# A change to a kernel

A Trainium2 kernel in raw Bass. Each change is traced through the code before it is run; then its result is given, and at the end why.

## The inputs

From the reference program:

~~~python
kernel_name = 'mk_adj_resnorm_d1_adj_r2_861b0e'
_drawn_inputs = setup_inputs
def setup_inputs(seed: int=0):
    np.random.seed(seed)
    _w = jnp.asarray
    def _rec_inputs():
        import jax
        import jax.numpy as jnp
        _gk = jax.random.key(seed)
        x = 7.22e-05 + 1 * jax.random.normal(jax.random.fold_in(_gk, 1), (64, 128, 256), jnp.float32)
        _a = jax.random.bernoulli(jax.random.fold_in(_gk, 2), 0.0625, (64, 128, 128))
        _a = jnp.logical_or(_a, jnp.swapaxes(_a, -1, -2))
        _a = jnp.logical_or(_a, jnp.eye(128, dtype=bool))
        _af = _a.astype(jnp.float32)
        _af = _af * jax.random.uniform(jax.random.fold_in(_gk, 3), (64, 128, 128), jnp.float32, 0.05, 1)
        adj = _af
        return (x, adj)
    x, adj = _rec_inputs()
    def _L0_gnn_setup():
        import jax, jax.numpy as jnp
        import numpy as np
        EPS_LN = 1e-05
        def hypergraph_conv(x, adj, W, b):
            N, C, _ = adj.shape
            H = (adj != 0).astype(x.dtype)
            w = adj.reshape(N, -1)[:, :C]
            xw = jnp.einsum('ncd,hd->nch', x, W)
            Dn = jnp.einsum('nce,ne->nc', H, w)
            Dn = jnp.where(Dn > 0, 1.0 / Dn, 0.0)
            Be = H.sum(axis=1)
            Be = jnp.where(Be > 0, 1.0 / Be, 0.0)
            m = Be[:, :, None] * jnp.einsum('nce,nch->neh', H, xw)
            out = Dn[:, :, None] * jnp.einsum('nce,neh->nch', H, m)
            return out + b
        def layer_norm(x, g, b):
            mu = jnp.mean(x, axis=-1, keepdims=True)
            var = jnp.var(x, axis=-1, keepdims=True)
            return (x - mu) * jax.lax.rsqrt(var + EPS_LN) * g + b
        key = jax.random.key(seed)
        ks = jax.random.split(key, 4)
        N, C, Din, Dh, Dout = (16, 512, 256, 512, 256)
        x = jax.random.normal(ks[0], (N, C, Din), dtype=jnp.float32)
        adj = jax.random.uniform(ks[1], (N, C, C), dtype=jnp.float32, minval=0.1, maxval=1.0)
        W1 = jax.random.normal(ks[2], (Dh, Din), dtype=jnp.float32) * (1.0 / np.sqrt(Din))
        b1 = jnp.zeros((Dh,), dtype=jnp.float32)
        gamma = jnp.ones((Dh,), dtype=jnp.float32)
        beta = jnp.zeros((Dh,), dtype=jnp.float32)
        W2 = jax.random.normal(ks[3], (Dout, Dh), dtype=jnp.float32) * (1.0 / np.sqrt(Dh))
        b2 = jnp.zeros((Dout,), dtype=jnp.float32)
        return {'x': x, 'adj': adj, 'W1': W1, 'b1': b1, 'gamma': gamma, 'beta': beta, 'W2': W2, 'b2': b2}
    _L0_gnn_all = _L0_gnn_setup()
    _L0_gnn_in = {k: v for k, v in _L0_gnn_all.items() if k in ('W1', 'b1', 'gamma', 'beta', 'W2', 'b2')}
    del _L0_gnn_all
    return {'x': x, 'adj': adj, 'L0_gnn_W1': _L0_gnn_in['W1'], 'L0_gnn_b1': _L0_gnn_in['b1'], 'L0_gnn_gamma': _L0_gnn_in['gamma'], 'L0_gnn_beta': _L0_gnn_in['beta'], 'L0_gnn_W2': _L0_gnn_in['W2'], 'L0_gnn_b2': _L0_gnn_in['b2']}
def setup_inputs(seed=0):
    import zlib
    import numpy as np
    out = dict(_drawn_inputs(seed))
    spreads = {'L0_gnn_b1': (0.0, 0.1),
     'L0_gnn_gamma': (1.0, 0.2),
     'L0_gnn_beta': (0.0, 0.1),
     'L0_gnn_b2': (0.0, 0.342)}
    factors = {}
    for name, (base, spread) in spreads.items():
        noise = np.random.default_rng([zlib.crc32(name.encode()), seed]).standard_normal(out[name].shape)
        drawn = base * np.exp(spread * noise) if base else spread * noise
        out[name] = jnp.asarray(drawn.astype(out[name].dtype))
    for name, factor in factors.items():
        out[name] = (out[name] * factor).astype(out[name].dtype)
    return out
~~~

## The kernel

This version passes the check below. Parts that the changes do not touch are left out, as marked.

~~~python
from contextlib import ExitStack
import concourse.bass as bass
from concourse import mybir
ALU = mybir.AluOpType
ACT = mybir.ActivationFunctionType
F32 = mybir.dt.float32
F32R = mybir.dt.float32r
BF16 = mybir.dt.bfloat16
P = 128
# ... lines 10 to 17 stand in the diff
    HID = W1.shape[0]
    DOUT = W2.shape[0]
    KD, KH = DIN // P, HID // P
    G = N // PER
    assert C == P and DIN == DOUT == 2 * P and HID == BANK and G >= 6
    W2COLS = DOUT + 2
# ... lines 24 to 27 left out
    with ExitStack() as ctx:
        def sb(name, shape, dt=F32):
            return ctx.enter_context(nc.sbuf_tensor(name, shape, dt))
        def sem(name):
            return ctx.enter_context(nc.semaphore(name))
        ident = sb("ident", [P, P])
# ... lines 34 to 39 stand in the diff
        w2_raw = sb("w2_raw", [P, KD, HID])
        vec_rows = sb("vec_rows", [KH, P])
        vec = sb("vec", [P, KH])
        w1_hi = sb("w1_hi", [P, KD, HID], F32R)
        w1_lo = sb("w1_lo", [P, KD, HID], F32R)
        gamma_b = sb("gamma_b", [P, HID])
        beta_b = sb("beta_b", [P, HID])
        w2_g = sb("w2_g", [P, KD, HID])
# ... lines 48 to 51 left out
        w2_hi = sb("w2_hi", [P, KH, W2COLS], F32R)
        w2_lo = sb("w2_lo", [P, KH, DOUT], F32R)
# ... lines 54 to 70 left out
        at_sb = sb("at_sb", [P, 3, PER, P])
# ... lines 72 to 74 left out
        r_hi = sb("r_hi", [P, 2, KH, PER * P], F32R)
        r_lo = sb("r_lo", [P, 2, KH, PER * P], F32R)
# ... lines 77 to 83 left out
        g_sb = sb("g_sb", [P, PER, DOUT])
# ... lines 85 to 92 left out
        bank_s = ctx.enter_context(nc.psum_tensor("bank_s", [P, 2, BANK], F32))
        bank_v = ctx.enter_context(nc.psum_tensor("bank_v", [P, 2, BANK], F32))
        bank_g = ctx.enter_context(nc.psum_tensor("bank_g", [P, PER, BANK], F32))
        bank_h, bank_q = bank_s[:, 0], bank_s[:, 1]
        bank_h_bf = bank_h.bitcast(BF16)
        s_parts = bank_s[:, :, 0:2 * HCOLS].rearrange("p b (n e) -> p b n e", n=2)
        last_z = [bank[:, 0:DOUT] for bank in (bank_v[:, 0], bank_v[:, 1], bank_h, bank_q)]
        MEAN = DOUT
        ON_PE = 3
        turned_a = bank_q
        d_rows = nc.dram_tensor("d_rows", [G, P, PER], F32, kind="Internal").ap()
        turned_q = bank_g[:, PER - 1]
        w2_turned_in = bank_g[:, 2:4].rearrange("p b (k o) -> p (b k) o", k=2)
        weights_in = [sem(f"weights_in{n}") for n in range(4)]
        edges_in, edges_turned, edges_ready = sem("edges_in"), sem("edges_turned"), sem("edges_ready")
        adj_in = [sem(f"adj_in{n}") for n in range(3)]
        first_adj, first_h, first_turned, first_ht = sem("first_adj"), sem("first_h"), sem("first_turned"), sem("first_ht")
        first_b, first_htb, first_s, first_d = sem("first_b"), sem("first_htb"), sem("first_s"), sem("first_d")
# ... lines 111 to 116 stand in the diff
        w2_high_in, gamma_in, beta_in = sem("w2_high_in"), sem("gamma_in"), sem("beta_in")
        w2_scaled, w2_step, w2_mean_ready = sem("w2_scaled"), sem("w2_step"), sem("w2_mean_ready")
        w2_centred, w2_turned, w2_hi_ready, w2_ready = sem("w2_centred"), sem("w2_turned"), sem("w2_hi_ready"), sem("w2_ready")
        beta_scaled, c2_step, c2_mean_ready = sem("beta_scaled"), sem("c2_step"), sem("c2_mean_ready")
        diag_ready, c2_made, c2_ready = sem("diag_ready"), sem("c2_made"), sem("c2_ready")
        h_ready, h_turned, ht_ready = sem("h_ready"), sem("h_turned"), sem("ht_ready")
        h_dma_turned = sem("h_dma_turned")
        d_stored, d_row_in = sem("d_stored"), [sem("d_row_even"), sem("d_row_odd")]
        b_step, b_ready, htb_ready, wcol_ready = sem("b_step"), sem("b_ready"), sem("htb_ready"), sem("wcol_ready")
        s_made, degree_step, d_ready = sem("s_made"), sem("degree_step"), sem("d_ready")
        a_ready, a_turned, at_ready = sem("a_ready"), sem("a_turned"), sem("at_ready")
        u_made, u_hi_ready, u_lo_ready = sem("u_made"), sem("u_hi_ready"), sem("u_lo_ready")
        v_made, relu_ready, sq_ready = sem("v_made"), sem("relu_ready"), sem("sq_ready")
        r_hi_ready, r_lo_ready, pairs_ready = sem("r_hi_ready"), sem("r_lo_ready"), sem("pairs_ready")
        q_ready, q_turned, q_summed = sem("q_ready"), sem("q_turned"), sem("q_summed")
        g_made, stat1_step, var1_ready, rstd1_ready = sem("g_made"), sem("stat1_step"), sem("var1_ready"), sem("rstd1_ready")
        g_ready, y_made, xb_ready, z_ready = sem("g_ready"), sem("y_made"), sem("xb_ready"), sem("z_ready")
        stats_ready, mean2_ready = sem("stats_ready"), sem("mean2_ready")
# ... lines 135 to 140 stand in the diff
            return slice(n * P, (n + 1) * P)
        def graphs(half):
            return slice(0, PER) if half is None else slice(half * (PER // 2), (half + 1) * (PER // 2))
        def each(half):
            return range(PER)[graphs(half)]
# ... lines 146 to 151 stand in the diff
        @block.sync
        def _(sp):
# ... lines 154 to 162 left out
            def turn_h(j):
                sp.wait_ge(h_ready, j + 1)
                if j > ON_PE:
                    sp.wait_ge(h_dma_turned, 16 * (j - ON_PE))
                if j >= ON_PE + 2:
                    sp.wait_ge(ht_ready, j - 1)
                sp.dma_start_transpose(turned_h[:, j % 2], h_sb[:, j % 2].rearrange("p n c -> p (n c)")).then_inc(
                    h_dma_turned, 16)
# ... lines 171 to 224 left out
        def _(pe):
            def turn_h(j):
                pe.wait_ge(h_ready, j + 1)
                if j == 1:
                    pe.wait_ge(at_ready, 1)
                elif j == 2:
                    pe.wait_ge(a_ready, 2)
                for n in range(PER):
                    mm = pe.transpose(bank_h_bf[:, graph(n)], h_sb[:, j % 2, n], ident_b[:, :])
                mm.then_inc(h_turned, 1)
            def make_s(j, half=None):
                if half != 1:
                    pe.wait_ge(htb_ready, j + 1)
                    pe.wait_ge(wcol_ready, j + 1)
                    pe.wait_ge(a_ready, min(j, ON_PE))
                    pe.wait_ge(at_ready, j)
                for n in each(half):
                    mm = pe.matmul(s_parts[:, n // 2, n % 2], ht_sb[:, j % 2, n], htb_sb[:, j % 2, n],
                                   start=True, stop=True)
                if half != 0:
                    mm.then_inc(s_made, 1)
            def turn_a(j):
                pe.wait_ge(a_ready, j + 1)
                for n in range(PER):
                    mm = pe.transpose(turned_a[:, graph(n)], a_sb[:, n], ident[:, :])
                mm.then_inc(a_turned, 1)
# ... lines 251 to 276 left out
            def make_g(i, n):
                if n == PER - 1:
                    pe.wait_ge(q_summed, 2 * i + 2)
                for k in range(KH):
# ... lines 281 to 284 left out
                    pe.matmul(bank_g[:, n, 0:DOUT], r_hi[:, i % 2, k, graph(n)], w2_lo[:, k], start=False, stop=False,
                              skip_group_check=True)
                for k in range(KH):
                    if n == 0:
                        pe.wait_ge(r_lo_ready, i * KH + (k + 1))
                    mm = pe.matmul(bank_g[:, n, 0:W2COLS], r_lo[:, i % 2, k, graph(n)], w2_hi[:, k], start=False,
                                   stop=(k == KH - 1))
                if n % 2:
                    mm.then_inc(g_made, 1)
# ... lines 294 to 309 stand in the diff
                pe.wait_ge(g_ready, i * 2)
                for n in range(PER):
                    mm = pe.transpose(turned_q[:, graph(n)], q_sb[:, graph(n)], ident[:, :])
                mm.then_inc(q_turned, 1)
            def make_y(i, half):
                pe.wait_ge(g_ready, i * 2 + (half + 1))
                if i < LAST - 2:
                    pe.wait_ge(relu_ready, (i + 1) * KH + 3 + half)
                elif i == LAST - 2:
                    pe.wait_ge(at_ready, G)
                else:
                    pe.wait_ge(z_ready, 2 * (i - 1) + half + 1)
                for n in each(half):
# ... lines 323 to 337 stand in the diff
                    mm = pe.transpose(bank_v[:, c, graph(k)], w1_raw[:, k, graph(c)], ident[:, :])
                mm.then_inc(w1_turned, 1)
            def turn_w2(c):
                pe.wait_ge(w2_centred, c + 1)
                pe.wait_ge(ht_ready, 1)
                for k in range(KH):
                    mm = pe.transpose(w2_turned_in[:, k, graph(c)], w2_g[:, c, graph(k)], ident[:, :])
                mm.then_inc(w2_turned, 1)
            def turn_first_h(half):
                pe.wait_ge(h_ready if half else first_h, 1)
                for n in each(half):
                    mm = pe.transpose(bank_g[:, 2 + half].bitcast(BF16)[:, graph(n)], h_sb[:, 0, n], ident_b[:, :])
                mm.then_inc(h_turned if half else first_turned, 1)
            def make_first_s(half):
                pe.wait_ge(htb_ready if half else first_htb, 1)
                pe.wait_ge(wcol_ready, 1)
                for n in each(half):
                    mm = pe.matmul(s_parts[:, half, n % 2], ht_sb[:, 0, n], htb_sb[:, 0, n], start=True, stop=True)
                mm.then_inc(s_made if half else first_s, 1)
            def turn_first_a(half):
                pe.wait_ge(a_ready if half else first_a, 1)
                for n in each(half):
                    mm = pe.transpose(bank_s[:, half, graph(n % 2)], a_sb[:, n], ident[:, :])
# ... lines 361 to 375 left out
            def make_first_v():
                def add(k, c, w, u, first=False, last=False):
                    return pe.matmul(bank_v[:, k], w[:, c, graph(k)], u[:, c], start=first, stop=last,
                                     skip_group_check=True)
# ... lines 380 to 388 left out
                for k in range(2):
                    add(k, 1, w1_hi, u_hi)
                    add(k, 1, w1_lo, u_hi)
                    pe.wait_ge(u_lo_ready, KD)
                    add(k, 1, w1_hi, u_lo, last=True).then_inc(v_made, 1)
            def make_c2():
                pe.wait_ge(diag_ready, KD)
                pe.wait_ge(at_ready, 2)
# ... lines 397 to 411 stand in the diff
            turn_first_a(0)
            turn_w1(1)
            pe.wait_ge(weights_in[0], 16)
            pe.transpose(bank_g[:, 1, 0:KH], vec_rows[:, :], ident[0:KH, 0:KH]).then_inc(vec_turned, 1)
            turn_first_a(1)
            make_first_u()
# ... lines 418 to 425 stand in the diff
            for i in range(G):
                if i == LAST:
                    add_last_xb(0)
                if i:
# ... lines 430 to 451 stand in the diff
                    make_y(i, 0)
                make_g(i, 3)
# ... lines 454 to 460 stand in the diff
                    turn_a(2)
                if i and i + 3 < G:
                    make_s(i + 3, 0)
                if i < LAST - 1:
                    make_y(i, 0)
                make_y(i, 1)
                if i + 3 < G:
# ... lines 468 to 485 stand in the diff
            def read_ht(j):
                if j < ON_PE:
                    act.wait_ge(h_turned, j + 1)
                else:
                    act.wait_ge(h_dma_turned, 16 * (j - ON_PE + 1))
                act.wait_ge(b_ready, j)
                if j >= 2:
                    act.wait_ge(s_made, j - 1)
                for n in range(PER):
                    source = bank_h_bf[:, graph(n)] if j < ON_PE else turned_h[:, j % 2, n]
                    ins = nc.scalar.activation(ht_sb[:, j % 2, n], source, ACT.Copy,
                                               accum_out=members[:, n:n + 1])
                ins.then_inc(ht_ready, 1)
            def make_htb(j):
                act.wait_ge(b_ready, j + 1)
                if j >= 2:
                    act.wait_ge(s_made, j - 1)
                for n in range(PER):
                    ins = nc.scalar.activation(htb_sb[:, j % 2, n, 0:P], ht_sb[:, j % 2, n], ACT.Copy,
                                               scale=binv[:, 1, n:n + 1])
                ins.then_inc(htb_ready, 1)
# ... lines 507 to 517 left out
            def split_u(j):
                for c in range(KD):
                    act.wait_ge(u_made, j * KD + (c + 1))
                    nc.scalar.activation(u_hi[:, c], (bank_v if j else bank_g)[:, c], ACT.Copy).then_inc(u_hi_ready, 1)
            def read_first_ht(half):
                act.wait_ge(h_turned if half else first_turned, 1)
                for n in each(half):
                    ins = nc.scalar.activation(ht_sb[:, 0, n], bank_g[:, 2 + half].bitcast(BF16)[:, graph(n)], ACT.Copy,
                                               accum_out=members[:, n:n + 1])
                ins.then_inc(ht_ready if half else first_ht, 1)
# ... lines 528 to 533 stand in the diff
                                     ACT.Copy).then_inc(at_ready if half else first_at, 1)
            def relu(i, k):
                act.wait_ge(v_made, i * KH + (k + 1))
                if i:
                    act.wait_ge(r_lo_ready, (i - 1) * KH + (k + 1))
                nc.scalar.activation(r_sb[:, k], bank_v[:, k % 2], ACT.Relu,
                                     bias=vec[:, k:k + 1]).then_inc(relu_ready, 1)
            def square(i, k):
                act.wait_ge(relu_ready, i * KH + (k + 1))
                if i:
# ... lines 544 to 550 stand in the diff
                if half:
# ... lines 552 to 557 stand in the diff
                    act.wait_ge(var1_ready, i * 2)
                for n in range(PER):
                    ins = nc.scalar.activation(scratch[:, n], turned_q[:, graph(n)], ACT.Copy, scale=1.0 / HID,
                                               accum_out=sum_sq[:, n:n + 1])
                    if n % 2:
                        ins.then_inc(q_summed, 1)
            def normalise_last():
                act.wait_ge(stored[1], landed(LAST - 2, 2))
                for part, graphs_done in enumerate((each(0), [2])):
                    act.wait_ge(last_shift2_ready, part + 1)
                    for n in graphs_done:
                        ins = nc.scalar.activation(z_sb[:, 1, n], last_z[n], ACT.Identity,
                                                   bias=last_shift2[:, n:n + 1], scale=rstd2[:, 1, n:n + 1])
                    ins.then_inc(last_out_ready[part], 1)
                act.wait_ge(last_out_ready[1], 1)
                act.dma_start(out_dram[:, LAST * PER + 2:LAST * PER + 3], z_sb[:, 1, 2:3]).then_inc(stored[1], 16)
            act.dma_start(edge_rows[:, :], adj[:, 0, :]).then_inc(edges_in, 16)
            act.dma_start(vec_rows[:, :], b1.rearrange("(k p) -> k p", p=P)).then_inc(weights_in[0], 16)
# ... lines 576 to 590 stand in the diff
            split_w1(1)
            split_u(0)
            read_ht(1)
            act.wait_ge(vec_ready, 1)
            relu(0, 0)
# ... lines 596 to 638 stand in the diff
                if i == 0:
                    read_at(2)
                square(i + 1, 3)
                if i:
                    normalise(i - 1, 1)
                if i + 2 < G:
                    split_u(i + 2)
        @block.vector
        def _(dve):
            def make_h(j):
                dve.wait_ge(adj_in[j % 3], landed(j, 3))
                if 2 <= j < ON_PE + 2:
                    dve.wait_ge(h_turned, j - 1)
                elif j >= ON_PE + 2:
                    dve.wait_ge(h_dma_turned, 16 * (j - 2 - ON_PE + 1))
                nc.vector.tensor_scalar(h_sb[:, j % 2], adj_sb[:, j % 3], 0.0, None,
                                        ALU.not_equal).then_inc(h_ready, 1)
# ... lines 656 to 668 left out
            def make_b(j):
                dve.wait_ge(ht_ready, j + 1)
                nc.vector.tensor_scalar(binv[:, 0], members[:, :], 1.0, None, ALU.max).then_inc(b_step, 1)
                dve.wait_ge(b_step, j + 1)
                dve.wait_ge(htb_ready, j)
                nc.vector.reciprocal(binv[:, 1], binv[:, 0]).then_inc(b_ready, 1)
# ... lines 675 to 702 left out
            def split_r(i, k):
                dve.wait_ge(r_hi_ready, i * KH + (k + 1))
                if i >= 2:
                    dve.wait_ge(g_made, (i - 1) * 2)
                nc.vector.tensor_tensor(r_lo[:, i % 2, k], r_sb[:, k], r_hi[:, i % 2, k].bitcast(F32),
                                        ALU.subtract).then_inc(r_lo_ready, 1)
# ... lines 709 to 717 left out
            def add_squares(i):
                for pair in range(2):
                    add_pair(i, pair)
                add_pairs(i)
            def make_z(i, half):
# ... lines 723 to 728 left out
                nc.vector.scalar_tensor_tensor(out=z_sb[:, i % 2, pair].rearrange("p n d -> p (n d)"),
                                               in0=xb_sb[:, i % 2, pair].rearrange("p n d -> p (n d)"),
                                               scalar=2.0, in1=y_bank(i, half), op0=ALU.mult,
                                               op1=ALU.add).then_inc(z_ready, 1)
            def take_stats2(i, half):
                dve.wait_ge(z_ready, i * 2 + (half + 1))
                for n in each(half):
# ... lines 736 to 744 stand in the diff
                    ins = nc.vector.bn_aggr(mv_sb[:, last, n], bn_sb[:, n])
                ins.then_inc(mean2_ready, 1)
                dve.wait_ge(mean2_ready, done + 1)
                nc.vector.tensor_scalar(mean2[:, last, part], mv_sb[:, last, part, 0], -1.0, None, ALU.mult)
                nc.vector.tensor_scalar(var2[:, last, part], mv_sb[:, last, part, 1], EPS, None,
                                        ALU.add).then_inc(var2_ready, 1)
            def centre_w2(c):
                dve.wait_ge(w2_scaled, c + 1)
                nc.vector.bn_stats(w2_bn[:, 0, c], w2_g[:, c]).then_inc(w2_step, 1)
                dve.wait_ge(w2_step, c + 1)
                nc.vector.bn_aggr(w2_mv[:, 0, c], w2_bn[:, 0, c]).then_inc(w2_mean_ready, 1)
# ... lines 756 to 765 stand in the diff
                dve.wait_ge(c2_step, c + 1)
                nc.vector.bn_aggr(w2_mv[:, 1, c], w2_bn[:, 1, c]).then_inc(c2_mean_ready, 1)
                dve.wait_ge(c2_mean_ready, c + 1)
                nc.vector.tensor_scalar(c2_diag[:, c], ident[:, :], w2_mv[:, 1, c, 0:1], float(HID), ALU.mult,
                                        ALU.mult).then_inc(diag_ready, 1)
            def read_c2():
                dve.wait_ge(c2_made, 1)
                nc.vector.tensor_copy(c2[:, :], bank_q[:, 0:DOUT]).then_inc(c2_ready, 1)
# ... lines 774 to 777 left out
            def make_first_htb(half):
                part = graphs(half)
# ... lines 780 to 798 left out
            def split_w1(c):
                dve.wait_ge(w1_hi_ready, c + 1)
                nc.vector.tensor_tensor(w1_lo[:, c], bank_v[:, c], w1_hi[:, c].bitcast(F32),
                                        ALU.subtract).then_inc(w1_ready, 1)
            def make_at(j, half):
# ... lines 804 to 807 left out
                ins = nc.vector.tensor_tensor(at_sb[:, j % 3, graphs(half)], s_parts[:, half, :, 0:P],
                                              d_row[:, j % 2].rearrange("p (c n) -> p n c", n=PER)[:, graphs(half)],
# ... lines 810 to 815 stand in the diff
            make_first_htb(1)
# ... lines 817 to 819 left out
            for n in each(1):
                ins = nc.vector.tensor_scalar(a_sb[:, n], s_parts[:, 1, n % 2, 0:P], dinv[:, 0, n:n + 1], None, ALU.mult)
            ins.then_inc(a_ready, 1)
            split_w1(0)
# ... lines 824 to 853 stand in the diff
                    take_stats2(i - 1, 0)
                    take_stats2(i - 1, 1)
# ... lines 856 to 862 stand in the diff
                if i == LAST - 1:
                    make_z(i, 0)
                    take_stats2(i, 0)
# ... lines 866 to 874 stand in the diff
                    make_z(i, 0)
# ... lines 876 to 878 left out
                    split_r(i + 1, 2)
                    split_r(i + 1, 3)
                else:
                    split_r(i + 1, 2)
# ... lines 883 to 888 left out
            def make_last_var1(n):
                dve.wait_ge(last_g_made if n == 2 else g_made, 1 if n == 2 else G * 2)
                dve.wait_ge(q_summed, G * 2)
                nc.vector.scalar_tensor_tensor(out=stat1[:, 0, n:n + 1], in0=bank_g[:, n, MEAN:MEAN + 1],
                                               scalar=bank_g[:, n, MEAN + 1:MEAN + 2], in1=sum_sq[:, n:n + 1],
                                               op0=ALU.mult, op1=ALU.add).then_inc(last_step, 1)
                dve.wait_ge(last_step, n - 1)
                nc.vector.tensor_scalar(stat1[:, 1, n:n + 1], stat1[:, 0, n:n + 1], 0.0, EPS, ALU.max,
                                        ALU.add).then_inc(last_var1, 1)
            def read_last_g(n):
                dve.wait_ge(last_rstd1, n - 1)
                nc.vector.scalar_tensor_tensor(out=g_sb[:, n], in0=bank_g[:, n, 0:DOUT], scalar=rstd1[:, n:n + 1],
                                               in1=c2[:, :], op0=ALU.mult, op1=ALU.add).then_inc(last_g_ready, 1)
# ... lines 902 to 908 stand in the diff
                    ins = nc.vector.bn_stats(bn_sb[:, n], last_z[n])
# ... lines 910 to 916 stand in the diff
            read_last_g(2)
            read_last_g(3)
            for half in range(2):
# ... lines 920 to 926 stand in the diff
        def _(pool):
            def copy_w(j):
                pool.wait_ge(edges_ready, 1)
                if j >= 2:
                    pool.wait_ge(s_made, j - 1)
                nc.gpsimd.tensor_copy(htb_sb[:, j % 2, :, P],
                                      edge_cols[:, j * PER:(j + 1) * PER]).then_inc(wcol_ready, 1)
            def inverse_std1(i, half):
                part = graphs(half)
# ... lines 936 to 938 left out
            def add_b2(i, half=None):
# ... lines 940 to 952 left out
                nc.gpsimd.tensor_tensor(xb_sb[:, i % 2, part], x_sb[:, i % 3, part],
                                        b2_half[:, :].unsqueeze(1).to_broadcast([P, n, DOUT]),
                                        ALU.add).then_inc(xb_ready, 2 if half is None else 1)
            def split_r(i, k):
                pool.wait_ge(relu_ready, i * KH + (k + 1))
                if i >= 2:
                    pool.wait_ge(g_made, (i - 1) * 2)
# ... lines 960 to 972 stand in the diff
                nc.gpsimd.tensor_tensor(shift2[:, part], mean2[:, 0, part], rstd2[:, 0, part],
                                        ALU.mult).then_inc(shift2_ready, 1)
            nc.gpsimd.memset(ident_b[:, :], 0.0).then_inc(consts_zeroed, 1)
            nc.gpsimd.memset(ident[:, :], 0.0).then_inc(consts_zeroed, 1)
            for n, m in enumerate((ident_b, ident)):
# ... lines 978 to 981 left out
            for n, mean in enumerate((1.0 / HID, -1.0 / HID)):
                nc.gpsimd.memset(w2_hi[:, :, DOUT + n:DOUT + n + 1].bitcast(F32), mean)
            nc.gpsimd.memset(ones[:, :], 1.0).then_inc(consts_ready, 1)
            copy_w(0)
            copy_w(1)
            pool.wait_ge(gamma_in, 16)
            for c in range(KD):
                pool.wait_ge(w2_high_in if c else weights_in[2], 16)
# ... lines 990 to 997 stand in the diff
            nc.gpsimd.tensor_scalar(b2_half[:, :], b2_half[:, :], 0.5, 1.0, ALU.mult,
# ... lines 999 to 1027 stand in the diff
def kernel(**inputs):
    import numpy as _np
# ... lines 1030 to 1042 left out
~~~

## The check

Each version is built for the chip and then run in the instruction-level simulator with its race detector on. The run must end, and the outputs must be finite and agree with the reference within bounds. A version can fail by a data race, a semaphore race, a deadlock, NaN or inf, wrong values, a read of memory that it has not written, or a refusal by the build. The simulator fills memory that was never written with NaN and refuses most reads of bytes that still belong to an earlier tile.

## Change 1, to the kernel above

~~~diff
--- before.py
+++ after.py
@@ -10,8 +10,8 @@
 PER = 4
 BANK = 512
 EPS = 1e-5
-WARM_UP = 13
-KEEP_WARM = 13
+WARM_UP = 22
+KEEP_WARM = 2
 TINY = 1.1754944e-38
 def hypergraph_block(nc, x, adj, W1, b1, gamma, beta, W2, b2, out):
     N, C, DIN = x.shape
@@ -34,6 +34,7 @@
         ident_b = sb("ident_b", [P, P], BF16)
         ones = sb("ones", [P, P])
         ident_2 = sb("ident_2", [P, P])
+        warm_b = sb("warm_b", [P, P], BF16)
         half_power = sb("half_power", [P, PER])
         warm = sb("warm", [P, 1])
         w1_raw = sb("w1_raw", [P, KH, DIN])
@@ -111,6 +112,7 @@
         first_a, first_a_turned, first_at = sem("first_a"), sem("first_a_turned"), sem("first_at")
         x_in = [sem(f"x_in{n}") for n in range(3)]
         stored = [sem("stored_even"), sem("stored_odd")]
+        warm_ready = sem("warm_ready")
         consts_zeroed, consts_ready = sem("consts_zeroed"), sem("consts_ready")
         vec_turned, vec_ready = sem("vec_turned"), sem("vec_ready")
         w1_turned, w1_hi_ready, w1_ready = sem("w1_turned"), sem("w1_hi_ready"), sem("w1_ready")
@@ -135,6 +137,7 @@
         var2_ready, rstd2_ready, shift2_ready = sem("var2_ready"), sem("rstd2_ready"), sem("shift2_ready")
         out_ready, last_out_ready = sem("out_ready"), [sem("last_out_low"), sem("last_out_2"), sem("last_out_3")]
         last_shift2_ready = sem("last_shift2_ready")
+        older_low_done = sem("older_low_done")
         half_out_ready, last_g_made, last_step = sem("half_out_ready"), sem("last_g_made"), sem("last_step")
         last_var1, last_rstd1, last_g_ready, last_y_made = (sem(f"last_{n}") for n in ("var1", "rstd1", "g_ready", "y_made"))
         def graph(n):
@@ -146,6 +149,8 @@
         def landed(j, ring):
             return 16 * (j // ring + 1)
         LAST = G - 1
+        def norm_step(i, half):
+            return i + 1 if half is None else LAST + 2 * (i - LAST + 1) + half
         def y_bank(i, half):
             return (bank_s if i >= LAST - 2 else bank_v)[:, half]
         block = ctx.enter_context(nc.Block())
@@ -294,16 +299,26 @@
                 elif i == LAST and n == 2:
                     mm.then_inc(last_g_made, 1)
             def make_first_g():
-                pe.wait_ge(w2_hi_ready, 1)
-                for part, ready, last in ((r_hi, r_hi_ready, False), (r_lo, r_lo_ready, True)):
+                def add(n, k, r, w, cols, first=False, last=False):
+                    return pe.matmul(bank_g[:, n, 0:cols], r[:, 0, k, graph(n)], w[:, k], start=first, stop=last,
+                                     skip_group_check=True)
+                pe.wait_ge(w2_hi_ready, KD)
+                for n in range(2):
                     for k in range(KH):
-                        pe.wait_ge(ready, k + 1)
-                        pe.matmul(bank_g[:, 0, 0:W2COLS], part[:, 0, k, graph(0)], w2_hi[:, k],
-                                  start=(k == 0 and not last), stop=(last and k == KH - 1), skip_group_check=True)
-                pe.wait_ge(w2_ready, 1)
-                for k in range(KH):
-                    pe.matmul(bank_g[:, 0, 0:DOUT], r_hi[:, 0, k, graph(0)], w2_lo[:, k], start=False, stop=(k == KH - 1),
-                              skip_group_check=True)
+                        pe.wait_ge(r_hi_ready, k + 1)
+                        add(n, k, r_hi, w2_hi, W2COLS, first=(k == 0))
+                for k in range(KH - 1):
+                    pe.wait_ge(r_lo_ready, k + 1)
+                    for n in range(2):
+                        add(n, k, r_lo, w2_hi, W2COLS)
+                pe.wait_ge(w2_ready, KD)
+                for n in range(2):
+                    for k in range(KH):
+                        add(n, k, r_hi, w2_lo, DOUT)
+                pe.wait_ge(r_lo_ready, KH)
+                for n in range(2):
+                    mm = add(n, KH - 1, r_lo, w2_hi, W2COLS, last=True)
+                mm.then_inc(g_made, 1)
             def turn_q(i):
                 pe.wait_ge(q_ready, i + 1)
                 pe.wait_ge(q_summed, i * 2)
@@ -323,15 +338,18 @@
                     mm = pe.matmul(y_bank(i, half)[:, (n % 2) * DOUT:(n % 2 + 1) * DOUT], at_sb[:, i % 3, n], g_sb[:, n],
                                    start=True, stop=True)
                 mm.then_inc(y_made, 1)
-            def add_last_xb(half):
+            def add_last_xb(half, only=None):
                 pe.wait_ge(consts_ready, 5)
                 pe.wait_ge(xb_ready, LAST * 2 + half + 1)
-                for n in each(half):
+                for n in each(half) if only is None else [only]:
                     if half:
                         pe.wait_ge(z_ready, LAST * 2 - 3 + n)
                     else:
                         pe.wait_ge(relu_ready, G * KH - 1 + n)
                     pe.matmul(last_z[n], ident_2[:, :], xb_sb[:, 1, n], start=True, stop=False)
+            def keep_warm(times):
+                for _ in range(times):
+                    pe.transpose(bank_q[:, :].bitcast(BF16)[:, graph(0)], warm_b[:, :], warm_b[:, :])
             def turn_w1(c):
                 pe.wait_ge(weights_in[1], 16)
                 for k in range(KH):
@@ -397,15 +415,15 @@
                 for c in range(KD):
                     mm = pe.matmul(bank_q[:, graph(c)], ones[:, :], c2_diag[:, c], start=True, stop=True)
                 mm.then_inc(c2_made, 1)
+            pe.wait_ge(warm_ready, 1)
+            keep_warm(WARM_UP)
             pe.wait_ge(consts_ready, 2)
-            for _ in range(WARM_UP):
-                pe.transpose(bank_q[:, :].bitcast(BF16)[:, graph(0)], ident_b[:, :], ident_b[:, :])
             turn_first_h(0)
+            keep_warm(KEEP_WARM)
+            turn_first_h(1)
             pe.wait_ge(edges_in, 16)
             pe.transpose(bank_g[:, 0, 0:N], edge_rows[:, :], ident[0:N, 0:N]).then_inc(edges_turned, 1)
-            turn_first_h(1)
-            for _ in range(KEEP_WARM):
-                pe.transpose(bank_q[:, :].bitcast(BF16)[:, graph(0)], ident_b[:, :], ident_b[:, :])
+            keep_warm(5 * KEEP_WARM)
             make_first_s(0)
             make_first_s(1)
             turn_w1(0)
@@ -418,8 +436,8 @@
             turn_h(1)
             make_first_v()
             make_v(0, 2)
+            turn_w2(0)
             make_v(0, 3)
-            turn_w2(0)
             turn_w2(1)
             make_s(1)
             make_first_g()
@@ -430,22 +448,19 @@
                     make_g(i, 0)
                 if 0 < i < LAST:
                     turn_q(i)
-                make_g(i, 1)
-                if i == 0:
-                    turn_a(1)
-                    turn_h(2)
+                if i:
+                    make_g(i, 1)
                 if i == LAST:
                     turn_q(i)
                 elif i:
                     make_v(i + 1, 0)
                 make_g(i, 2)
                 if i == 0:
+                    turn_a(1)
+                    turn_h(2)
+                    turn_q(0)
                     make_u(1)
-                    turn_q(0)
-                    make_c2()
                     make_v(1, 0)
-                    pe.wait_ge(c2_ready, 1)
-                    make_s(2)
                 elif i < LAST:
                     make_v(i + 1, 1)
                 if i == LAST - 1:
@@ -454,7 +469,10 @@
                 if i == LAST:
                     break
                 if i == 0:
+                    make_c2()
                     make_v(1, 1)
+                    pe.wait_ge(c2_ready, 1)
+                    make_s(2)
                 make_v(i + 1, 2)
                 make_v(i + 1, 3)
                 if i == 0:
@@ -468,18 +486,17 @@
                     make_s(i + 3, 1 if i else None)
                 if i + 2 < G:
                     make_u(i + 2)
-            for half in range(2):
-                if half:
-                    add_last_xb(1)
-                for n in each(half):
-                    if half:
-                        pe.wait_ge(last_g_ready, n - 1)
-                    else:
-                        pe.wait_ge(g_ready, LAST * 2 + 1)
-                    mm = pe.matmul(last_z[n], at_sb[:, LAST % 3, n], g_sb[:, n], start=False, stop=True)
-                    if half:
-                        mm.then_inc(last_y_made, 1)
-                if half == 0:
+            for n in range(PER):
+                if n % 2 == 0:
+                    add_last_xb(1, 2 + n // 2)
+                if n >= 2:
+                    pe.wait_ge(last_g_ready, n - 1)
+                else:
+                    pe.wait_ge(g_ready, LAST * 2 + 1)
+                mm = pe.matmul(last_z[n], at_sb[:, LAST % 3, n], g_sb[:, n], start=False, stop=True)
+                if n >= 2:
+                    mm.then_inc(last_y_made, 1)
+                elif n == 1:
                     mm.then_inc(y_made, 1)
         @block.scalar
         def _(act):
@@ -528,6 +545,10 @@
             def split_w1(c):
                 act.wait_ge(w1_turned, c + 1)
                 nc.scalar.activation(w1_hi[:, c], bank_v[:, c], ACT.Copy).then_inc(w1_hi_ready, 1)
+            def split_w2(c):
+                act.wait_ge(w2_turned, c + 1)
+                nc.scalar.activation(w2_hi[:, :, graph(c)], w2_turned_in[:, :, graph(c)],
+                                     ACT.Copy).then_inc(w2_hi_ready, 1)
             def read_first_at(half):
                 act.wait_ge(a_turned if half else first_a_turned, 1)
                 nc.scalar.activation(at_sb[:, 0, graphs(half)].rearrange("p n c -> p (n c)"), bank_s[:, half, 0:2 * P],
@@ -544,7 +565,7 @@
                     act.wait_ge(pairs_ready, i * 2)
                 nc.scalar.activation(sq_sb[:, k], r_sb[:, k], ACT.Square).then_inc(sq_ready, 1)
             def normalise(i, half):
-                act.wait_ge(shift2_ready, i + 1)
+                act.wait_ge(shift2_ready, i + 1 if i < LAST - 1 else norm_step(i, half))
                 for n in each(half):
                     ins = nc.scalar.activation(z_sb[:, i % 2, n], z_sb[:, i % 2, n], ACT.Identity,
                                                bias=shift2[:, n:n + 1], scale=rstd2[:, 0, n:n + 1])
@@ -552,6 +573,8 @@
                     ins.then_inc(out_ready, 1)
                 elif i == LAST - 1:
                     ins.then_inc(half_out_ready, 1)
+                elif i == LAST - 2:
+                    ins.then_inc(older_low_done, 1)
             def sum_q(i):
                 act.wait_ge(q_turned, i + 1)
                 if i:
@@ -576,15 +599,15 @@
             act.wait_ge(consts_ready, 2)
             nc.scalar.activation(warm[:, :], ident[:, 0:1], ACT.Copy)
             read_first_ht(0)
+            read_first_ht(1)
             act.wait_ge(edges_turned, 1)
             nc.scalar.activation(edge_cols[:, :], bank_g[:, 0, 0:N], ACT.Copy).then_inc(edges_ready, 1)
-            read_first_ht(1)
             act.wait_ge(first_d, 3)
             for n in each(0):
                 ins = nc.scalar.activation(a_sb[:, n], s_parts[:, 0, n, 0:P], ACT.Copy, scale=dinv[:, 0, n:n + 1])
             ins.then_inc(first_a, 1)
+            read_first_at(0)
             split_w1(0)
-            read_first_at(0)
             act.wait_ge(vec_turned, 1)
             nc.scalar.activation(vec[:, :], bank_g[:, 1, 0:KH], ACT.Copy).then_inc(vec_ready, 1)
             read_first_at(1)
@@ -596,43 +619,42 @@
             relu(0, 1)
             make_htb(1)
             relu(0, 2)
+            split_w2(0)
             relu(0, 3)
-            act.wait_ge(w2_turned, KD)
-            nc.scalar.activation(w2_hi[:, :, 0:DOUT], w2_turned_in, ACT.Copy).then_inc(w2_hi_ready, 1)
+            split_w2(1)
             square(0, 0)
             square(0, 1)
+            square(0, 2)
+            square(0, 3)
             make_a(1)
-            square(0, 2)
             read_at(1)
-            square(0, 3)
             read_ht(2)
             for i in range(G):
                 if i == 0:
                     split_u(1)
-                    make_htb(2)
-                    read_ht(3)
                 if i and i + 3 < G:
                     read_ht(i + 3)
+                if i == LAST:
+                    normalise(i - 1, 0)
                 sum_q(i)
                 if i == LAST:
-                    normalise(i - 1, 0)
                     normalise(i - 1, 1)
                     normalise_last()
                     break
                 if i == 0:
-                    relu(1, 0)
-                    square(1, 0)
+                    make_htb(2)
+                    read_ht(3)
+                elif i + 3 < G:
+                    make_htb(i + 3)
+                relu(i + 1, 0)
+                square(i + 1, 0)
+                relu(i + 1, 1)
+                square(i + 1, 1)
+                if i:
+                    normalise(i - 1, 0)
+                else:
                     make_htb(3)
                     make_a(2)
-                else:
-                    if i + 3 < G:
-                        make_htb(i + 3)
-                    relu(i + 1, 0)
-                    square(i + 1, 0)
-                relu(i + 1, 1)
-                square(i + 1, 1)
-                if i:
-                    normalise(i - 1, 0)
                 relu(i + 1, 2)
                 square(i + 1, 2)
                 relu(i + 1, 3)
@@ -736,9 +758,11 @@
                     ins = nc.vector.bn_stats(bn_sb[:, n], z_sb[:, i % 2, n])
                 ins.then_inc(stats_ready, 1)
             def make_var2(i, half=None):
-                part, done = graphs(half), i + (half or 0)
-                last = 0 if half is None else 1
-                if half is None and i:
+                part, done = graphs(half), norm_step(i, half) - 1
+                last = 1 if i == LAST else 0
+                if half == 0 and i == LAST - 1:
+                    dve.wait_ge(older_low_done, 1)
+                elif i and i < LAST:
                     dve.wait_ge(out_ready, i)
                 dve.wait_ge(stats_ready, i * 2 + (2 if half is None else half + 1))
                 for n in each(half):
@@ -756,10 +780,10 @@
                 dve.wait_ge(w2_mean_ready, c + 1)
                 nc.vector.tensor_scalar(w2_g[:, c], w2_g[:, c], w2_mv[:, 0, c, 0:1], None,
                                         ALU.subtract).then_inc(w2_centred, 1)
-            def split_w2():
-                dve.wait_ge(w2_hi_ready, 1)
-                nc.vector.tensor_tensor(w2_lo[:, :, :], w2_turned_in, w2_hi[:, :, 0:DOUT].bitcast(F32),
-                                        ALU.subtract).then_inc(w2_ready, 1)
+            def split_w2(c):
+                dve.wait_ge(w2_hi_ready, c + 1)
+                nc.vector.tensor_tensor(w2_lo[:, :, graph(c)], w2_turned_in[:, :, graph(c)],
+                                        w2_hi[:, :, graph(c)].bitcast(F32), ALU.subtract).then_inc(w2_ready, 1)
             def sum_beta(c):
                 dve.wait_ge(beta_scaled, c + 1)
                 nc.vector.bn_stats(w2_bn[:, 1, c], w2_beta[:, c]).then_inc(c2_step, 1)
@@ -810,6 +834,7 @@
                                               ALU.mult)
                 if half:
                     ins.then_inc(at_ready, 1)
+            nc.vector.memset(warm_b[:, :], 0.0).then_inc(warm_ready, 1)
             make_first_h(0)
             make_first_h(1)
             make_first_htb(0)
@@ -824,30 +849,27 @@
             make_h(1)
             split_w1(1)
             split_u(0)
+            make_b(1)
             centre_w2(0)
-            make_b(1)
             centre_w2(1)
             split_r(0, 0)
             split_r(0, 1)
+            split_w2(0)
+            split_r(0, 2)
+            split_w2(1)
+            make_d(1)
+            split_r(0, 3)
             make_h(2)
-            split_r(0, 2)
-            split_r(0, 3)
-            split_w2()
-            make_d(1)
+            add_squares(0)
+            make_h(3)
+            make_b(2)
             sum_beta(0)
-            sum_beta(1)
-            make_h(3)
             for i in range(LAST):
-                if i == 0:
-                    add_squares(0)
-                    make_b(2)
                 if i and i + 2 < G:
                     make_d(i + 2)
                 split_u(i + 1)
                 if i == 0:
-                    read_c2()
-                    make_b(3)
-                    make_d(2)
+                    sum_beta(1)
                 if i:
                     if i + 3 < G:
                         make_b(i + 3)
@@ -856,7 +878,11 @@
                 make_var1(i, 0)
                 if i:
                     make_var2(i - 1)
+                else:
+                    read_c2()
                 read_g(i, 0)
+                if i == 0:
+                    make_b(3)
                 if i + 4 < G:
                     make_h(i + 4)
                 split_r(i + 1, 0)
@@ -866,9 +892,13 @@
                 if i and i + 2 < G:
                     make_at(i + 2, 0)
                 make_var1(i, 1)
+                if i == LAST - 1:
+                    make_var2(i, 0)
                 if i and i + 2 < G:
                     make_at(i + 2, 1)
                 read_g(i, 1)
+                if i == 0:
+                    make_d(2)
                 split_r(i + 1, 1)
                 add_pair(i + 1, 0)
                 if i + 2 < LAST:
@@ -902,7 +932,7 @@
             def take_last_stats2(half):
                 if half == 0:
                     dve.wait_ge(y_made, LAST * 2 + 1)
-                    dve.wait_ge(mean2_ready, LAST)
+                    dve.wait_ge(mean2_ready, norm_step(LAST - 1, 1))
                 for n in each(half):
                     if half:
                         dve.wait_ge(last_y_made, n - 1)
@@ -910,7 +940,7 @@
                 ins.then_inc(stats_ready, 1)
             take_stats2(LAST - 1, 1)
             make_var1(LAST, 0)
-            make_var2(LAST - 1)
+            make_var2(LAST - 1, 1)
             make_last_var1(2)
             read_g(LAST, 0)
             make_last_var1(3)
@@ -920,7 +950,7 @@
                 take_last_stats2(half)
                 make_var2(LAST, half)
             dve.wait_ge(stored[1], landed(LAST - 2, 2))
-            dve.wait_ge(rstd2_ready, G + 1)
+            dve.wait_ge(rstd2_ready, norm_step(LAST, 1))
             nc.vector.tensor_scalar(z_sb[:, 1, 3], last_z[3], mean2[:, 1, 3:4], rstd2[:, 1, 3:4], ALU.add,
                                     ALU.mult).then_inc(last_out_ready[2], 1)
         @block.gpsimd
@@ -960,13 +990,13 @@
                 nc.gpsimd.tensor_scalar(r_hi[:, i % 2, k], r_sb[:, k], 1.0, 1.0, ALU.mult,
                                         ALU.mult).then_inc(r_hi_ready, 1)
             def inverse_std2(i, half=None):
-                part, done = graphs(half), i + (half or 0)
-                last = 0 if half is None else 1
+                part, done = graphs(half), norm_step(i, half) - 1
+                last = 1 if i == LAST else 0
                 pool.wait_ge(var2_ready, done + 1)
                 nc.gpsimd.tensor_tensor(rstd2[:, last, part], var2[:, last, part], half_power[:, part],
                                         ALU.pow).then_inc(rstd2_ready, 1)
                 pool.wait_ge(rstd2_ready, done + 1)
-                if half is not None:
+                if i == LAST:
                     nc.gpsimd.tensor_tensor(last_shift2[:, part], mean2[:, 1, part], rstd2[:, 1, part],
                                             ALU.mult).then_inc(last_shift2_ready, 1)
                     return
@@ -990,8 +1020,9 @@
                 nc.gpsimd.tensor_tensor(w2_g[:, c], w2_raw[:, c], gamma_b[:, :], ALU.mult).then_inc(w2_scaled, 1)
             for k in range(KH):
                 split_r(0, k)
+            copy_w(2)
             pool.wait_ge(beta_in, 16)
-            pool.wait_ge(r_lo_ready, KH)
+            pool.wait_ge(q_ready, 1)
             for c in range(KD):
                 nc.gpsimd.tensor_tensor(w2_beta[:, c], w2_raw[:, c], beta_b[:, :], ALU.mult).then_inc(beta_scaled, 1)
             pool.wait_ge(weights_in[3], 16)
@@ -999,29 +1030,33 @@
                                     ALU.mult).then_inc(consts_ready, 1)
             nc.gpsimd.tensor_scalar(ident_2[:, :], ident[:, :], 2.0, 1.0, ALU.mult, ALU.mult).then_inc(consts_ready, 1)
             pool.wait_ge(consts_ready, 5)
-            copy_w(2)
             for i in range(LAST):
                 if i + 3 < G:
                     copy_w(i + 3)
-                for half in range(2):
-                    add_b2(i, half)
+                add_b2(i, 0)
+                if i:
+                    add_b2(i, 1)
                 inverse_std1(i, 0)
                 if i == LAST - 1:
                     add_b2(LAST, 0)
                 split_r(i + 1, 0)
                 if i:
                     inverse_std2(i - 1)
+                else:
+                    add_b2(0, 1)
                 split_r(i + 1, 1)
                 inverse_std1(i, 1)
+                if i == LAST - 1:
+                    inverse_std2(i, 0)
                 split_r(i + 1, 2)
                 split_r(i + 1, 3)
             add_b2(LAST, 1)
             inverse_std1(LAST, 0)
-            inverse_std2(LAST - 1)
             for n in each(1):
                 pool.wait_ge(last_var1, n - 1)
                 nc.gpsimd.tensor_tensor(rstd1[:, n:n + 1], stat1[:, 1, n:n + 1], half_power[:, n:n + 1],
                                         ALU.pow).then_inc(last_rstd1, 1)
+            inverse_std2(LAST - 1, 1)
             for half in range(2):
                 inverse_std2(LAST, half)
 _INS = ["x", "adj", "L0_gnn_W1", "L0_gnn_b1", "L0_gnn_gamma", "L0_gnn_beta", "L0_gnn_W2", "L0_gnn_b2"]
~~~

### Trace

1. Hunks in order.
   - Constants: WARM_UP 22, KEEP_WARM 2. New SBUF `warm_b` [128,128] BF16 (256 B per partition). New semaphores `warm_ready`, `older_low_done`; new `norm_step`.
   - PE: `make_first_g` covers bank_g 0 and 1 and increments `g_made` once. `add_last_xb(half, only)`. `keep_warm` writes bank_q. Start-up order: first_h(0), warm, first_h(1), edges. `turn_w2(0)` moves before `make_v(0,3)`. At i=0, `turn_a(1)`, `turn_h(2)`, `turn_q(0)` come after `make_g(0,2)`, and `make_c2`, `make_s(2)` come later. The last y loop is reordered.
   - ACT: `split_w2(c)`, order changes, `normalise` waits on norm_step.
   - DVE: make_var2 halves, `split_w2(c)`, order changes.
   - Pool: inverse_std2 halves, `copy_w(2)` earlier, beta after `q_ready`.

2. `norm_step` numbers, G=16, LAST=15. norm_step(15,0)=15+2=17 and (15,1)=18; (14,0)=15 and (14,1)=16; (13,None)=14. The increments of var2, rstd2 and shift2 are thus 14 full steps, then two for graph group 14, then two for 15. For var2 and rstd2, `done + 1` equals norm_step each time. For shift2, groups 0..13 give 14, then 15 and 16. `normalise(14,0)` waits 15 and `normalise(14,1)` waits 16. The counts agree.

3. Is `take_last_stats2`'s `mean2_ready` wait right? mean2_ready rises once per make_var2, so 16 after (14,1), and the wait is norm_step(14,1)=16. The final `rstd2_ready` wait is 18. Both match.

4. Can overwriting mean2 by `make_var2(14,0)`, and rstd2/shift2 by `inverse_std2(14,0)` behind it, meet `normalise(13,·)` still reading? `make_var2(14,0)` writes the low part and waits `older_low_done` 1, set by `normalise(13,0)`. normalise(13,0) is called at loop i=14, after `square(15,1)`. relu(15,1) needs v_made from `make_v(15,1)`, which PE issues after `make_g(14,2)` at i=14. On DVE, `make_var2(14,0)` follows `make_var1(14,1)`, itself needing g_made 30 from `make_g(14,3)`. Does PE need anything behind DVE's blocked point before make_v(15,1)? It precedes make_g(14,3), so no. Square(15,1) waits relu(15,1) and `pairs_ready`, from `add_squares(14)`, already issued. relu(15,1) waits `r_lo_ready` of group 14, earlier. Hence older_low_done arrives without help from later DVE work.
   make_var2(14,1) falls in `elif i and i < LAST`, waiting `out_ready` 14; out_ready comes from normalise(i,1) for i up to 13, plausibly 14 increments. `stats_ready` 29 for (14,0): take_stats2(14,0) precedes it in the i==LAST-1 branch, which is printed ahead of it (`make_z(i, 0)` / `take_stats2(i, 0)`). That make_z(14,0) needs y_made of half 0 for i=14. The line sits before `make_var1(i, 0)` or after; either case the context is diffed as unchanged.

5. The branch `make_z(i, 0)`, `take_stats2(i, 0)` at i==14 is printed at line 862, just after the region where `split_r(i + 1, 0)` stands and before `make_at`/`make_var1(i,1)`. In that version PE runs `make_y(14,0)` at `if i == LAST - 1: ... make_y(i, 0)` before `make_g(i, 3)`, so y precedes. Fine.

6. Pool order against DVE at i=14: inverse_std2(14,0) follows `inverse_std1(14,1)` and waits var2_ready 15, from DVE's make_var2(14,0). DVE then goes to `read_g(14,1)`, needing rstd1 from inverse_std1(14,1), which Pool issues first. Then `split_r(15,2)` on Pool feeds DVE's split_r later. No cycle. shift2 write after rstd2: guarded as before; the reader normalise(13,0) is covered through var2_ready by older_low_done. Closed.

7. End of Pool: rstd1 for `each(1)` runs before `inverse_std2(14,1)`. DVE order: take_stats2(14,1), make_var1(15,0), make_var2(14,1), make_last_var1(2), read_g(15,0), make_last_var1(3). Does make_var2(14,1) block? It waits out_ready, its own stats and its own `mean2_ready` only. ACT at LAST: normalise(14,0), then `sum_q(15)`, then normalise(14,1). sum_q needs q_turned from `turn_q(15)` and q_ready. normalise(14,0) needs shift2 15: inverse_std2(14,0), issued in the loop at i=14. No loop. make_last_var1 needs q_summed 32 from sum_q(15); sum_q waits `var1_ready` 30, done. Closed.

8. Final PE loop: n=0 calls add_last_xb(1,2), writing last_z[2]=bank_h; n=2 calls add_last_xb(1,3), bank_q. They wait `z_ready` LAST*2-3+n = 29 for n=2 and 30 for n=3: z(14,0), z(14,1) released. Both are produced by DVE's make_z before its read_g(15,0), and `add_last_xb(1,2)` waits `xb_ready` 32, from Pool `add_b2(LAST, 1)`. At n=0 PE now waits on these before g_ready. turned_q is bank_g 3, not bank_q, so no overlap. xb count: group i=0 gives two, 2*15+2=32. Fine. Is z(14,1) on DVE waiting on PE's later work? make_y(14,1) is at i=14. Closed. last_z[2] matmul at n=2 still follows its start.

9. bank_q at start: keep_warm writes bank_q through column 0..63 (bf16 128). After turn_first_h(1), five more: ten transposes. make_first_s(1) then writes s_parts[:,1] (bank_q) on the same engine in order. No reader of bank_q before. warm_b is written by DVE memset and PE waits `warm_ready` 1. Transpose identity zero gives zeros, never read. Legal: bf16 into bf16, even count.
   turn_first_h(0) after `consts_ready` 2 reads ident_b: its wait remains ahead. edge transposing to bank_g[0] on PE, read by ACT after edges_turned; ACT order first_ht(0), first_ht(1), edges matches.

10. ACT start: read_first_at(0) before split_w1(0). read_first_at(0) needs turn_first_a(0); PE order turn_w1(0), turn_first_a(0), turn_w1(1). DVE split_w1(0) waits w1_hi 1. Nothing in PE's turn_first_a(0) waits on w1_hi. Closed.

11. w2 split: turn_w2(0) waits `w2_centred` 1 and ht_ready 1. DVE's centre_w2(0) follows `make_b(1)`, which waits `ht_ready` 2 from read_ht(1), after PE turn_h(1) (before make_first_v). ACT split_w2(0) follows relu(0,2); PE make_v(0,2) precedes turn_w2(0). make_b(1) also waits htb_ready 1. DVE make_b(1) and centre_w2 precede split_r(0,0), fine. make_htb(1) needs b_ready 2, given. PE make_v(0,2) waits relu(0,0) for bank_v; ACT relu(0,0) depends on v_made, vec_ready. Closed.
   PSUM: w2_turned_in covers banks 2 and 3 of bank_g, [p,(b k),o] with k=2. turn_w2(0) writes columns graph(0) of all four k; turn_w2(1) writes graph(1), in both banks.

12. Is there a bank collision? While PE runs turn_w2(1) into banks 2 and 3, ACT `split_w2(0)` may read the same banks, released by w2_turned 1. PE between: `turn_w2(0)`, `make_v(0,3)`, `turn_w2(1)`. turn_w2(1) waits `w2_centred` 2 and ht_ready 1 only. make_v(0,3) uses bank_v[1], requiring relu_ready 2 (relu(0,1)), presumably not split_w2(0), which ACT issues after relu(0,2). The old ACT read waited `w2_turned` KD, and old DVE w2_hi_ready after that, so no overlap existed. Now ACT split_w2(0) and DVE split_w2(0) read banks 2 and 3 while PE writes other columns of the same banks. By the Trainium skill's PSUM page, any two of these engines on one bank and quadrant at once collide, disjoint columns included.

13. Does any line order them? PE reaches turn_w2(1) after make_v(0,3), with no wait on w2_hi_ready or w2_ready. DVE's centre_w2(1) runs before split_r(0,0), so w2_centred 2 is early. ACT split_w2(0) could start right when turn_w2(0) ends, with PE in make_v(0,3) (matmuls over 512 columns), then turn_w2(1). DVE's split_w2(0) follows ACT's. ACT split_w2(0) and ACT/DVE pairs: DVE split_w2(0) (w2_hi 1) against ACT split_w2(1) on the same banks also is unordered: ACT split_w2(1) waits w2_turned 2 only, after relu(0,3). So two pairs share banks 2 and 3 with nothing ordering them.

14. Does the check count bank sharing of disjoint bytes? The kernel elsewhere avoids it: first-phase halves use separate banks (`bank_s[:, half]`, `bank_g[:, 2 + half]`). But `turn_w1(0)` and `turn_w1(1)` use bank_v[c], separate too. `bank_q[:, graph(c)]` in make_c2 is read only after both. In `read_last_g`/`make_last_var1` one bank is used per n. The design keeps to bank ownership, supporting the suspicion.

15. Remaining: make_first_g. Its `g_made` 1 stands for n=1's increment; make_g(0,2) then writes bank 2 after w2_ready KD=2, which make_first_g waits. start on n=0,1 clears separate banks. Moved `turn_q(0)` into bank_g[3] after w2_ready 2; make_g(0,3) waits `q_summed` 2. sum_q(0) on ACT comes after split_u(1), which needs make_u(1); in PE make_u(1) follows turn_q(0). split_u(1) waits u_made 4: PE turn_q(0) needs q_ready, from Pool or DVE after add_squares, no ACT loop. make_c2 waits diag_ready 2 from sum_beta(1), after DVE split_u(1); beta waits q_ready 1. No cycle found.

16. Weighing: counts and deadlock paths close; the unordered use of banks 2 and 3 of bank_g by turn_w2(1) against split_w2(0) on ACT and DVE, and by ACT against DVE, stands open. The forecast is a data race of the bank-conflict kind.

Verdict before the run: it fails with a data race (chance of passing: 30 in 100).

### Result

The version failed with a data race.

~~~text
PsumBankConflict: PSUM bank conflict (core 0): Activation READ(bank_g) and the earlier PE WRITE(bank_g) both use PSUM bank 6, partitions 0-31, and nothing orders them: the earlier instruction is PE instruction #98 and engine Activation is only synchronized with PE instructions through #90.
Prior Instruction I-414 :  PE Matmult out=[dt.float32@bank_g_set+1408:[[2048, 128], [1, 128]]] in=[dt.float32@ident_set:[[128, 128], [1, 128]], dt.float32@w2_g_set+640:[[1024, 128], [1, 128]]] start_tensor_calc=True stop_tensor_calc=True is_transpose=True tile_size=(128, 128) tile_position=(0, 0) 
Current Instruction I-2410 : ACT Activation wait:S[w2_turned]>=1 out=[dt.float32r@w2_hi_set:[[1032, 128], [258, 4], [1, 128]]] in=[dt.float32@bank_g_set+1024:[[2048, 128], [256, 4], [1, 128]], 0, 1, 0] func=ActivationFunctionType.Copy  update:S[w2_hi_ready]++1
~~~

## Trying a fix

Steps 12 and 13 found it: I-414, `turn_w2(1)` at 1408 = 1024 + 384, shares bank 6 (`bank_g` bank 2) with I-2410, `split_w2(0)`, which waits `w2_turned` 1 only. One bank per `c` also separates step 13's second pair, without new waits.

~~~diff
--- before.py
+++ after.py
@@ -104,5 +104,5 @@
         d_rows = nc.dram_tensor("d_rows", [G, P, PER], F32, kind="Internal").ap()
         turned_q = bank_g[:, PER - 1]
-        w2_turned_in = bank_g[:, 2:4].rearrange("p b (k o) -> p (b k) o", k=2)
+        w2_turned_in = bank_g[:, 2:4].rearrange("p c (k o) -> p c k o", k=KH)
         weights_in = [sem(f"weights_in{n}") for n in range(4)]
         edges_in, edges_turned, edges_ready = sem("edges_in"), sem("edges_turned"), sem("edges_ready")
@@ -360,5 +360,5 @@
                 pe.wait_ge(ht_ready, 1)
                 for k in range(KH):
-                    mm = pe.transpose(w2_turned_in[:, k, graph(c)], w2_g[:, c, graph(k)], ident[:, :])
+                    mm = pe.transpose(w2_turned_in[:, c, k], w2_g[:, c, graph(k)], ident[:, :])
                 mm.then_inc(w2_turned, 1)
             def turn_first_h(half):
@@ -548,5 +548,5 @@
             def split_w2(c):
                 act.wait_ge(w2_turned, c + 1)
-                nc.scalar.activation(w2_hi[:, :, graph(c)], w2_turned_in[:, :, graph(c)],
+                nc.scalar.activation(w2_hi[:, :, graph(c)], w2_turned_in[:, c],
                                      ACT.Copy).then_inc(w2_hi_ready, 1)
             def read_first_at(half):
@@ -783,5 +783,5 @@
             def split_w2(c):
                 dve.wait_ge(w2_hi_ready, c + 1)
-                nc.vector.tensor_tensor(w2_lo[:, :, graph(c)], w2_turned_in[:, :, graph(c)],
+                nc.vector.tensor_tensor(w2_lo[:, :, graph(c)], w2_turned_in[:, c],
                                         w2_hi[:, :, graph(c)].bitcast(F32), ALU.subtract).then_inc(w2_ready, 1)
             def sum_beta(c):
~~~

Each `turn_w2(c)` now fills bank 2 + c with four blocks of 128 columns, exactly 512, and both `split_w2(c)` read only that bank. PE, ACT and DVE can then work on different `c` without sharing a bank. `make_first_g` still waits `w2_ready` KD before `make_g(0, 2)` and `turn_q(0)` reuse the banks. Counts and space stay as they were. The remaining risk is a fault in the large reordering that this one hid, or a left-out use of the view. Chance of passing: 83 in 100.

The patched version passed the check.

The run confirms that the printed layout change removes the reported conflict and that no further fault showed; on a chip the patched version was not run. It cures the fault: for each `c`, `turn_w2(c)` and both `split_w2(c)` use one bank that those of the other `c` do not touch. No wait is added, and the overlap that the change set out to gain stays.

## Why change 1 failed

PSUM accesses from two engines conflict by bank and quadrant, even at disjoint columns, as the Trainium skill's PSUM page states. Before the change ACT's single read waited for `w2_turned` KD, and DVE's read waited for ACT's. A chip would be harmed where accesses overlap: the page reports PSUM_COLLISION and wrong reads for a TensorE write against a ScalarE read. This kernel on a chip: not run.

The trace in hindsight. Steps 12 and 13 decided it.

Step 13 is false in "So two pairs share banks 2 and 3": there are three unordered pairs, PE `turn_w2(1)` with ACT `split_w2(0)`, PE `turn_w2(1)` with DVE `split_w2(0)`, and ACT `split_w2(1)` with DVE `split_w2(0)`. Step 16 lists all three.

Step 2 is false where it gives shift2 "two for 15": for `i == LAST`, `inverse_std2` increments `last_shift2_ready` and returns, so `shift2_ready` ends at 16, as the step's own later count says. Step 4 names `add_squares(14)`, but the printed code calls `add_squares` only for group 0, and the loop uses `add_pair(i + 1, 0)`. Step 5's branch `if i == LAST - 1:` is at line 863, not 862. None of these bears on the fault.

Step 14's doubt whether disjoint columns count is settled by the message. The message names only the PE–ACT pair; the two pairs with DVE were not run to a report, and the patched version has none of the three. Step 12's "presumably" about `make_v` rests on left-out lines, as does part of step 4.

To carry over. When one PSUM read guarded by a full count is split into per-part reads guarded by partial counts, map every part to its banks: if one part's access shares a bank and a quadrant with another engine's access to another part, disjoint columns do not keep the two apart, and they need an order between them or separate banks or quadrants.
